# A change to a kernel

A Trainium2 kernel in raw Bass. Each change is traced through the code before it is run; then its result is given, and at the end why.

## The inputs

From the reference program:

~~~python
kernel_name = 'mk_decoder_postln_d2_seqx_r8_5cd9e2'
~~~

The reference program's inputs, by name, type and shape:

~~~text
x: float32 [32, 64, 128]
ctx_1024: float32 [32, 64, 128]
L0_attn_ln1_g: float32 [128]
L0_attn_ln1_b: float32 [128]
L0_attn_ln2_g: float32 [128]
L0_attn_ln2_b: float32 [128]
L0_attn_W1: float32 [128, 512]
L0_attn_b1: float32 [512]
L0_attn_W2: float32 [512, 128]
L0_attn_b2: float32 [128]
L0_xattn_Wq: float32 [128, 128]
L0_xattn_bq: float32 [128]
L0_xattn_Wk: float32 [128, 128]
L0_xattn_bk: float32 [128]
L0_xattn_Wv: float32 [128, 128]
L0_xattn_bv: float32 [128]
L0_xattn_Wo: float32 [128, 128]
L0_xattn_bo: float32 [128]
L0_ffn_wg: float32 [128, 8]
L0_ffn_w1: float32 [8, 128, 512]
L0_ffn_b1: float32 [8, 512]
L0_ffn_w2: float32 [8, 512, 128]
L0_ffn_b2: float32 [8, 128]
L1_attn_W_write: float32 [128, 128]
L1_attn_W_read: float32 [128, 128]
L1_attn_decay: float32 []
L1_attn_log_alpha: float32 []
L1_xattn_w: float32 [128]
L1_xattn_u: float32 [128]
L1_ffn_attention_mask: float32 [4, 1, 512, 512]
L1_ffn_position_ids: int32 [4, 512]
L1_ffn_router_w: float32 [128, 1]
L1_ffn_router_b: float32 [1]
L1_ffn_wq: float32 [128, 128]
L1_ffn_wk: float32 [128, 128]
L1_ffn_wv: float32 [128, 128]
L1_ffn_wo: float32 [128, 128]
L1_ffn_w1: float32 [128, 512]
L1_ffn_w2: float32 [512, 128]
L1_ffn_ln1: float32 [128]
L1_ffn_ln2: float32 [128]
~~~

## The kernel

This version passes the check below. Parts that the changes do not touch are left out, as marked.

~~~python
from contextlib import ExitStack
import numpy as np
import concourse.bass as bass
from concourse import mybir
F32 = mybir.dt.float32
BF16 = mybir.dt.bfloat16
I32 = mybir.dt.int32
U32 = mybir.dt.uint32
ALU = mybir.AluOpType
ACT = mybir.ActivationFunctionType
AX = mybir.AxisListType.X
B, S, D = 32, 64, 128
T = B * S
P = 128
NT = T // P
NQ = NT // 4
H, HD = 16, 8
HG = H // 4
F = 512
FC = F // P
# ... lines 21 to 23 left out
LN_EPS = 1e-5
RMS_EPS = 1e-6
NEG = -1e30
KEEP = int(0.125 * S)
NSEL = KEEP - 1
BPS = P // KEEP
NS = B // BPS
BT = NT // NS
VW = 2 * (HD + 1)
def constants():
# ... lines 34 to 57 left out
    own_k = p[:, None] % KEEP == np.arange(KEEP)[None]
# ... lines 59 to 74 left out
    at, cols = {}, []
# ... lines 76 to 80 left out
        at[name] = (n, a.shape[1])
# ... lines 82 to 85 left out
def build(nc, io):
    with ExitStack() as ctx:
# ... lines 88 to 93 left out
        work = sb("work", [NT, D])
# ... lines 95 to 97 left out
        q_diag = sb("q_diag", [NT, 2, P])
        k_comp = sb("k_comp", [NT, 2, S])
        v_pair = sb("v_pair", [B, H // 2, VW])
# ... lines 101 to 105 left out
        neg_cap = sb("neg_cap", [2, H])
# ... lines 107 to 110 left out
        stats = sb("stats", [NT, 6])
        mv = sb("mv", [NT, 2])
        var_e = sb("var_e", [NT])
        rstd = sb("rstd", [NT])
        neg_half = sb("neg_half", [NT])
        con = sb("con", [CONST.shape[1]])
        ident_bf = sb("ident_bf", [P], BF16)
        mask_bf = sb("mask_bf", [2, S], BF16)
# ... lines 119 to 132 left out
        hT_flat = hT[:, :, :, :].rearrange("p a f n -> p (a f n)")
# ... lines 134 to 139 left out
        wqkv = sb("wqkv", [3 * D])
        fwo = sb("fwo", [D])
        fw1 = sb("fw1", [F])
        fw2 = sb("fw2", [FC, D])
        slots_x = sb("slots_x", [2, NS, D])
        slot_x0, slot_x = slots_x[:, 0], slots_x[:, 1]
        wq_own = slots_x[:, :, :, :].rearrange("p a g d -> p (a g) d")
        slot_wp = sb("slot_wp", [5 * NS])
        out_row = sb("out_row", [NS], I32)
        slot_mask = sb("slot_mask", [NS, S])
        slot_s = sb("slot_s", [8])
# ... lines 151 to 200 left out
        FACTS_AT = NS * P
        slot_facts = routing[:, 1200:1200 + 2 * NS * KEEP].rearrange("p (g c k) -> p g c k", c=2, k=KEEP)
        def rope_z(g, which, half):
            at = 3072 + g * 512 + which * 256 + half * P
            return hT_flat[:, at:at + P]
        def scrap(i):
            return mw2[:, i // 4, i % 4]
# ... lines 208 to 215 left out
        def con_at(name):
            a, n = CONST_AT[name]
            return con[:, a:a + n]
        ident = con_at("ident")
# ... lines 220 to 224 left out
        bank = ctx.enter_context(nc.psum_tensor("bank", [P, 8, 512], F32))
# ... lines 226 to 248 left out
        class Chain:
            def __init__(self, eng, s):
                self.eng, self.s, self.n = eng, s, 0
            def mark(self, ins):
                self.n += 1
                ins.then_inc(self.s, 1)
                return self.n
            def wait(self, n):
                self.eng.wait_ge(self.s, n)
# ... lines 258 to 262 left out
        ATT = ("spread", "scores", "shifted", "exp", "transposed", "evacuated", "weighted", "taken", "max", "pad")
        att = {s: names(s, *ATT[:n]) for s, n in (("self", len(ATT) - 2), ("cross", len(ATT)), ("slots", len(ATT) - 2))}
# ... lines 265 to 267 left out
        ln = {s: {**norm_sems, "tiles": NT * i, "quads": NQ * i, "turns": NQ * (i - (i > 2))}
              for i, s in enumerate(("ln1", "ln3", "ln4", "ln5", "ln8"))}
# ... lines 270 to 287 left out
        s_sel = names("sel", "rms", "weights", "chosen", "rows", "sel", "half", "half_sb", "gathered", "unselected", "placed")
        s_slot = names("slot", "squares", "rms", "hn", "pe", "act", "angle", "trig", "rope", "keys", "values", "mask", "written", "seeded")
# ... lines 290 to 299 left out
        def att_spread(pool, s, n, before=None, after=None, mult=nc.gpsimd.tensor_tensor, first=0):
            hm = con_at("head_of_row")[:, None, :, None].to_broadcast([P, 2, HG, S])
            for i in range(first, n):
                if before:
                    before(i)
                if i >= 2:
                    pool.wait_ge(s["scores"], i - 1)
                mult(k_heads[:, i % 2], k_comp[:, i, :, None, :].to_broadcast([P, 2, HG, S]),
                                        hm, ALU.mult).then_inc(s["spread"], 1)
                if after:
                    after(i)
# ... lines 311 to 398 left out
        def att_dve(dve, s, n, pad, link, also=None, beside=None):
# ... lines 400 to 450 left out
        def ln_dve(dve, s, link, head, tail, lag=8):
# ... lines 452 to 463 left out
        def rstd_of(pool, s, q, link, eps=LN_EPS):
            t = 4 * q
            pool.wait_ge(s["stats"], s["tiles"] + t + 4)
            link(nc.gpsimd.tensor_scalar(var_e[:, t:t + 4], mv[:, t:t + 4, 1], eps, None, ALU.add))
            nc.gpsimd.tensor_tensor(rstd[:, t:t + 4], var_e[:, t:t + 4], neg_half[:, t:t + 4], ALU.pow).then_inc(s["rstd"], 1)
        def ln_pool(pool, s, link, eps=LN_EPS):
            for q in range(NQ):
                rstd_of(pool, s, q, link, eps)
        def keep(bk, n):
            for _ in range(n):
                nc.tensor.matmul(bank[:, bk, :], ident_bf[:, :], mask_bf[:, 0, None, :].to_broadcast([P, 8, S]),
                                 start=True, stop=True)
        def ln_pe(pe, s, quad, src, other=None, fill=0):
            banks = s.get("banks", (6, 7))
            bk = banks[quad % len(banks)] if other is None else other
# ... lines 479 to 505 left out
        def _(sp):
# ... lines 507 to 517 left out
            sp.dma_start(choice_rows[0:TOPK * T, :].rearrange("(n p) d -> p n d", p=P),
                         hT[:, 0, 0, None, 0:D].to_broadcast([P, TOPK * NT, D])).then_inc(s_moe["zeroed"], 16)
# ... lines 520 to 522 left out
            for q in range(NQ):
                sp.wait_ge(ln["ln4"]["y"], ln["ln4"]["tiles"] + 4 * q + 4)
# ... lines 525 to 533 left out
            for q in range(NQ):
                sp.wait_ge(s_sel["unselected"], q + 1)
                sp.dma_start(io["out"][:, 4 * q:4 * q + 4], x_side[:, 4 * q:4 * q + 4]).then_inc(s_out, 16)
            sp.wait_ge(s_out, 16 * NQ)
            sp.wait_ge(s_sel["placed"], 16 * NS)
            sp.wait_ge(stage_end, 4)
        @block.gpsimd
        def _(pool):
            link = Chain(pool, s_pool)
            tt, ts = nc.gpsimd.tensor_tensor, nc.gpsimd.tensor_scalar
# ... lines 544 to 550 left out
            def norm1(i):
# ... lines 552 to 554 left out
                if 0 <= t < NT:
                    pool.wait_ge(att["self"]["taken"], t + 1)
                    tt(work[:, t], work[:, t], x_tok[:, t], ALU.add).then_inc(s_norm1["summed"], 1)
# ... lines 558 to 563 left out
                if i % 4 == 2 and 0 <= q < NQ:
# ... lines 565 to 567 left out
                    tt(own, own, rows[:, 4:5].to_broadcast([P, 4, D]), ALU.add).then_inc(s_side, 1)
# ... lines 569 to 587 left out
            for q in range(NQ):
                if q == NQ - 1:
                    pool.wait_ge(s_oTs, NQ + 1)
                    tt(work[:, NT - 4:NT], work[:, NT - 4:NT], rows[:, 6:7].to_broadcast([P, 4, D]), ALU.add).then_inc(s_side, 1)
                rstd_of(pool, ln["ln4"], q, link)
            pool.wait_ge(s_r["rows"], 1)
            tt(rank_hot[:, 24:32], row_index_bf[:, None, :].to_broadcast([P, 8, P]),
               route("row_of", TOPK * NT)[:, 24:32, None].to_broadcast([P, 8, P]), ALU.subtract).then_inc(s_r["rows"], 1)
# ... lines 596 to 602 left out
            pool.wait_ge(s_r["slots"], 1)
            for e in range(AHEAD):
                fetch(e)
            pool.wait_ge(s_r["slots"], 2)
# ... lines 607 to 621 left out
            def rms_of_all(q):
                r = slice(4 * q, 4 * q + 4)
                square, plus, twice = (route(n, NT)[:, r] for n in ("square", "plus", "twice"))
                link(tt(square, rstd[:, r], rstd[:, r], ALU.mult))
                link.mark(ts(plus, square, -LN_EPS, 1 + RMS_EPS, ALU.mult, ALU.add))
                link(ts(twice, square, -LN_EPS, 1 + LN_EPS / 4, ALU.mult, ALU.add))
                both = routing[:, ROUTE["twice"]:ROUTE["twice"] + 2 * NT].rearrange("p (a n) -> p a n", n=NT)
                tt(w_pos[:, 0:2, r], both[:, :, r], neg_half[:, None, r].to_broadcast([P, 2, 4]), ALU.pow).then_inc(s_sel["rms"], 1)
            def unselected(q):
                pool.wait_ge(ln["ln7"]["y"], 4 * q + 4)
                pool.wait_ge(s_sel["rms"], q + 1)
                for t in range(4 * q, 4 * q + 4):
                    last = ts(x_side[:, t], x_tok[:, t], w_pos[:, 0, t:t + 1], None, ALU.mult)
                last.then_inc(s_sel["unselected"], 1)
            rstd_of(pool, ln["ln5"], 0, link)
            for w in range(NQ + 2):
                if 1 <= w <= NQ:
                    rstd_of(pool, ln["ln6"], w - 1, link, LN_EPS / 4)
                if w >= 2:
                    rstd_of(pool, ln["ln7"], w - 2, link)
                if w + 1 < NQ:
                    rstd_of(pool, ln["ln5"], w + 1, link)
                if w < 2:
                    add_first(w + 2)
                if w >= 2:
                    pool.wait_ge(ln["ln7"]["rstd"], w - 1)
                    rms_of_all(w - 2)
                if w >= NQ:
# ... lines 650 to 664 stand in the diff
                pool.wait_ge(s["y"], s["tiles"] + g + 1)
                nc.gpsimd.indirect_dma_start(
                    out=io["out"].rearrange("p t d -> (p t) d"),
                    out_offset=bass.IndirectOffsetOnAxis(ap=out_row[:, g:g + 1], axis=0),
                    in_=slot_out[:, g], in_offset=None).then_inc(s_sel["placed"], 16)
            end_stage(pool, 1)
        @block.tensor
        def _(pe):
            mm, tr = nc.tensor.matmul, nc.tensor.transpose
            def cols4(bk, j, n=P):
                return bank[:, bk, j * n:(j + 1) * n]
            pe.wait_ge(s_con, 16)
            pe.wait_ge(s_setup, 3)
            mb = lambda j: (lambda i: mask_bf[:, j, None, :].to_broadcast([P, 8, S]))
            def turn_first():
                pe.wait_ge(att["self"]["shifted"], NT - 1)
                ln_pe(pe, ln["ln1"], 0, x_side, 1)
            def hidden_self(q):
                pe.wait_ge(ln["ln1"]["yT_out"], q + 1)
                for f in range(FC):
                    if q >= 1:
                        pe.wait_ge(s_hT, FC * (q - 1) + f + 1)
                    mm(bank[:, f], aw1[:, f * P:(f + 1) * P], xT[:, q * 512:(q + 1) * 512], start=True, stop=True)\
# ... lines 688 to 697 left out
            tr(bank[:, 4, 2 * P:3 * P], rows[:, 6], ident).then_inc(s_r["fold"], 1)
            pe.wait_ge(att["self"]["taken"], NT)
# ... lines 700 to 718 left out
            for q in range(NQ):
# ... lines 720 to 724 left out
                if q == 0:
                    pe.wait_ge(s_r["folded"], 1)
                    mm(bank[:, 4, 3 * P:3 * P + E], wo_turned, with_x[:, P:], start=True, stop=True)
                    mm(bank[:, 4, 3 * P + E:3 * P + 2 * E], bo_turned, with_x[:, P:], start=True, stop=True).then_inc(s_r["fold"], 1)
                if q == NQ - 1:
                    ln_pe(pe, ln["ln3"], 1, x_tok)
                pe.wait_ge(s_hT, FC * q + FC)
                if q >= 1:
                    pe.wait_ge(ln["ln2"]["stats"], 4 * q)
# ... lines 734 to 755 left out
            def late_queries(i):
# ... lines 757 to 763 left out
                if i in LAST_TILES:
                    pe.wait_ge(att["cross"]["taken"], i - 3)
# ... lines 766 to 780 left out
            def turn_out(q):
                if q >= 2:
                    pe.wait_ge(s_oTs, q - 1)
                pe.wait_ge(att["cross"]["taken"], 4 * q + 4)
# ... lines 785 to 880 left out
            def weights(q):
                if q in (1, 3):
                    pe.wait_ge(s_sel["sel"], q)
# ... lines 884 to 888 left out
                last.then_inc(s_sel["weights"], 1)
            def spread_places(q):
                pe.wait_ge(s_sel["chosen"], 2 * q + 1)
                if q >= 1:
                    pe.wait_ge(s_sel["sel"], q)
                mm(told_bank, con_at("ones")[0:KEEP], row_slots(q), start=True, stop=True).then_inc(s_sel["rows"], 1)
            def gather_rows(q):
                pe.wait_ge(s_sel["sel"], q + 1)
                pe.wait_ge(s_sel["rms"], q + 1)
                tiles = range(4 * q, 4 * q + 4)
# ... lines 899 to 901 left out
                if q >= NQ - 2:
                    pe.wait_ge(s_rec["taken"], NQ)
# ... lines 904 to 909 left out
                last.then_inc(s_sel["gathered"], 1)
            def gather_facts(q):
                g = q // 2
                if q >= 1:
                    pe.wait_ge(s_sel["half_sb"], q)
                else:
                    pe.wait_ge(s_lin["taken"], NQ)
# ... lines 917 to 920 left out
                last.then_inc(s_sel["half"], 1)
                pe.wait_ge(s_sel["chosen"], 2 * q + 2)
                at = FACTS_AT + 2 * KEEP * g
                mm(bank[64 * (q % 2):64 * (q % 2) + 64, 3, at:at + 2 * KEEP], con_at("row_slots")[0:KEEP], row_facts(q),
                   start=True, stop=True).then_inc(s_sel["gathered"], 1)
# ... lines 926 to 928 left out
            def gather_mask(q):
                pe.wait_ge(s_sel["half_sb"], q + 1)
# ... lines 931 to 937 left out
            def sums(q, fill):
                if q >= 1:
                    pe.wait_ge(s_rec["taken"], q)
# ... lines 941 to 964 left out
            def reads(q):
                if q >= 1:
                    pe.wait_ge(s_lin["taken"], q)
# ... lines 968 to 974 left out
            for w in range(NQ + 2):
# ... lines 976 to 987 left out
                if 1 <= w <= NQ:
                    ln_pe(pe, ln["ln6"], w - 1, x_tok, fill=1)
# ... lines 990 to 995 left out
                    gather_mask(0)
                    gather_rows(1)
                    spread_places(2)
                    gather_facts(1)
                    gather_rows(2)
                if w >= 2:
                    ln_pe(pe, ln["ln7"], w - 2, x_tok, fill=2 if w <= NQ else 0)
            gather_facts(2)
            gather_mask(1)
            weights(3)
# ... lines 1006 to 1071 stand in the diff
            link = Chain(act, s_act)
            A, cp = nc.scalar.activation, nc.scalar.copy
            def norm1(t):
                act.wait_ge(s_norm1["shift"], t // 4 + 1)
                A(x_side[:, t], work[:, t], ACT.Identity, bias=var_e[:, t:t + 1], scale=rstd[:, t:t + 1])\
                    .then_inc(ln["ln1"]["y"], 1)
            def norm1_quad(q):
                for t in range(4 * q, 4 * q + 4):
                    norm1(t)
            def turned1(q, other=None):
                act.wait_ge(ln["ln1"]["yT"], q + 1)
                A(xT[:, q * 512:(q + 1) * 512], bank[:, 7 if other is None else other, :], ACT.Identity, bias=col("ln1_b"),
# ... lines 1084 to 1087 left out
            att_act(act, att["self"], NT, False, first_turned, also=lambda i: i >= 12 and norm1(i - 12), mask="band")
            norm1_quad(1)
            act.wait_ge(s_moe["zeroed"], 32)
            def keys_out(q):
                act.wait_ge(s_kv, q + 1)
                for g in (0, 1):
                    last = A(k_comp[:, 4 * q:4 * q + 4, g, :],
                             bank[:, 5, g * 256:(g + 1) * 256].rearrange("p (t s) -> p t s", s=S),
                             ACT.Identity, bias=cols[:, COL["bk"] + g:COL["bk"] + g + 1])
                last.then_inc(s_k_free, 1)
            for q in range(NQ):
                if q >= 2:
                    act.wait_ge(s_o, 4 * (q - 1))
                for f in range(FC):
                    act.wait_ge(s_h, FC * q + f + 1)
                    A(hT[:, q % 2, f], bank[:, f], ACT.Relu, bias=cols[:, COL["b1"] + f:COL["b1"] + f + 1]).then_inc(s_hT, 1)
# ... lines 1104 to 1130 left out
            def turned_out(q):
# ... lines 1132 to 1134 left out
                cp(masked(q), bank[:, q % 2]).then_inc(s_oTs, 1)
# ... lines 1136 to 1147 left out
            cp(tiles22(work[:, NT - 4:NT]), projection(NQ - 1)[:, :, :, 0:P]).then_inc(s_oTs, 1)
# ... lines 1149 to 1152 left out
            link.wait(off)
            A(rank_hot[:, 16:24], rank_hot[:, 16:24], ACT.Relu, bias=con_at("ones")[:, 0:1], scale=-1.0).then_inc(s_r["exp"], 1)
            norm_act("ln4", 3)
            act.wait_ge(s_r["gap"], 1)
            A(route("e", NT), route("e", NT), ACT.Exp).then_inc(s_r["exp"], 1)
            link(A(col("t"), col("decay"), ACT.Exp, scale=-1.0))
            A(col("t3"), col("log_alpha"), ACT.Exp).then_inc(s_lin["consts"], 1)
            A(col("ed"), col("w"), ACT.Exp, scale=-1.0)
            A(col("eg"), col("w"), ACT.Exp).then_inc(s_rec["rates"], 1)
# ... lines 1162 to 1164 left out
            A(decay[:, :], con_at("decay_steps"), ACT.Exp, scale=col("log_gamma")).then_inc(s_lin["consts"], 1)
            act.wait_ge(s_lin["w"], 1)
            cp(wcomb[:, 2 * P:3 * P], bank[:, 3, 0:P]).then_inc(s_lin["w_sb"], 1)
            act.wait_ge(s_lin["w"], 2)
            cp(wcomb[:, 3 * P:4 * P], bank[:, 2, 0:P]).then_inc(s_lin["w_sb"], 1)
            def input_out(e):
                act.wait_ge(s_moe["turned"], e + 1)
                if e >= 2:
                    act.wait_ge(s_mh, FC * (e - 1))
                cp(probs[:, e % 2, 0:512], bank[:, 6 + e % 2]).then_inc(s_moe["xT"], 1)
            input_out(0)
            for e in range(E):
                if e >= 2:
                    act.wait_ge(s_mo, e - 1)
                for f in range(FC):
                    act.wait_ge(s_mh, FC * e + f + 1)
                    A(hT[:, e % 2, f], bank[:, f], ACT.Relu, bias=mb1[:, e, f:f + 1]).then_inc(s_mhT, 1)
# ... lines 1182 to 1194 left out
            def half_out(q):
                act.wait_ge(s_sel["half"], q + 1)
                cp(half_sb(q), bank[:, 2, 0:P]).then_inc(s_sel["half_sb"], 1)
            act.wait_ge(s_r["slots"], 2)
            gate_second(0)
            gate_second(1)
            for w in range(NQ + 2):
# ... lines 1202 to 1206 left out
                if q >= 0:
                    act.wait_ge(s_rec["tok"], q + 1)
                    cp(work[:, 4 * q:4 * q + 4].rearrange("p t d -> p (t d)"), bank[:, 6]).then_inc(s_rec["taken"], 1)
                q = w
                if q < NQ:
# ... lines 1212 to 1214 left out
                    cp(values_sb(q), bank[:, 1]).then_inc(s_lin["v_sb"], 1)
# ... lines 1216 to 1218 left out
                if 0 <= q < NQ:
# ... lines 1220 to 1224 left out
                    A(seqs(rec_b(q, 2))[:, :, 2:S], seqs(k)[:, :, 1:S - 1], ACT.Exp, scale=-1.0).then_inc(s_rec["scan"], 1)
                    A(rec_b(q, 0), k, ACT.Exp).then_inc(s_rec["exp_k"], 1)
                    A(rec_b(q, 3), k, ACT.Exp, bias=col("u")).then_inc(s_rec["exp"], 1)
                if w == 1:
                    gate(3)
                if w >= NQ:
                    half_out(w - NQ)
                if w >= 2:
                    norm_act("ln7", w - 2)
                    ln_act(act, ln["ln7"], w - 2)
            half_out(2)
            act.wait_ge(s_sel["gathered"], 2 * NQ - 1)
            cp(hT_flat[:, 256:512], bank[:, 0, 0:NS * P]).then_inc(s_slot["act"], 1)
# ... lines 1238 to 1262 stand in the diff
            link = Chain(dve, s_dve)
            tt, ts, stt, cp = nc.vector.tensor_tensor, nc.vector.tensor_scalar, nc.vector.scalar_tensor_tensor, nc.vector.tensor_copy
            dve.wait_ge(s_con, 16)
            cp(ident_bf[:, :], ident).then_inc(s_setup, 1)
            a = CONST_AT["band"][0]
            cp(mask_bf[:, :, :].rearrange("p a n -> p (a n)"), con[:, a:a + 2 * S]).then_inc(s_setup, 1)
            s1, told = ln["ln1"], {}
            def norm1(i):
                t = i - 5
                if 0 <= t < NT:
                    dve.wait_ge(s_norm1["summed"], t + 1)
                    told[t] = link.mark(nc.vector.bn_stats(stats[:, t], work[:, t]))
                t = i - 6
                if 0 <= t < NT:
                    link.wait(told[t])
                    nc.vector.bn_aggr(mv[:, t], stats[:, t]).then_inc(s1["stats"], 1)
                q = (i - 12) // 4
                if i % 4 == 0 and 0 <= q < NQ:
                    r = slice(4 * q, 4 * q + 4)
                    dve.wait_ge(s1["rstd"], q + 1)
                    stt(var_e[:, r], mv[:, r, 0], -1.0, rstd[:, r], ALU.mult, ALU.mult).then_inc(s_norm1["shift"], 1)
# ... lines 1284 to 1286 left out
            att_dve(dve, att["self"], NT, False, link, norm1)
# ... lines 1288 to 1292 left out
            dve.wait_ge(s_r["fold"], 1)
            stt(with_x[:, P:], bank[:, 4, 0:E], -1.0 / P, wg[:, :], ALU.mult, ALU.add)
            cp(wo_turned, bank[:, 4, P:2 * P])
            cp(bo_turned, bank[:, 4, 2 * P:3 * P]).then_inc(s_r["folded"], 1)
            cp(with_x[:, 0:P], ident)
            cp(with_o[:, 0:P], wo[:, :])
            def told_quad(s, q, summed):
                tiles = range(4 * q, 4 * q + 4)
                n = []
                for t in tiles:
                    link.wait(summed[t % 4])
                    n.append(link.mark(nc.vector.bn_stats(stats[:, t], work[:, t])))
                for t in tiles:
                    link.wait(n[t % 4])
                    nc.vector.bn_aggr(mv[:, t], stats[:, t]).then_inc(s["stats"], 1)
            def sum_quad(q):
                tiles = range(4 * q, 4 * q + 4)
# ... lines 1310 to 1313 left out
                dve.wait_ge(ln["ln2"]["stats"], 4 * q + 4)
                return [link.mark(stt(work[:, t], work[:, t], mv[:, t, 0:1], rows[:, 2], ALU.subtract, ALU.mult)) for t in tiles]
            def second_norm(q, centred):
                tiles = range(4 * q, 4 * q + 4)
                dve.wait_ge(ln["ln2"]["rstd"], q + 1)
                n = []
                for t in tiles:
                    link.wait(centred[t % 4])
# ... lines 1322 to 1337 left out
            for q in range(NQ):
                values_out(q)
                if q == 0:
                    dve.wait_ge(s_r["fold"], 2)
                    cp(with_o[:, P:], bank[:, 4, 3 * P:3 * P + E])
                    cp(logit_bias, bank[:, 4, 3 * P + E:3 * P + 2 * E]).then_inc(s_r["folded"], 1)
# ... lines 1344 to 1364 left out
            def shift(s, q):
                r = slice(4 * q, 4 * q + 4)
                dve.wait_ge(s["rstd"], s["quads"] + q + 1)
                stt(var_e[:, r], mv[:, r, 0], -1.0, rstd[:, r], ALU.mult, ALU.mult).then_inc(s_shift, 1)
# ... lines 1369 to 1460 left out
            for e in range(E):
# ... lines 1462 to 1469 left out
                tt(expert_y(e), bank[:, 4 + e % 2].rearrange("p (t d) -> p t d", d=D),
                   mb2[:, e:e + 1].to_broadcast([P, 4, D]), ALU.add).then_inc(s_moe["out"], 1)
# ... lines 1472 to 1478 left out
            def told(s, q, n=None):
                if n:
                    link.wait(n)
                marks = [link.mark(nc.vector.bn_stats(stats[:, t], work[:, t])) for t in range(4 * q, 4 * q + 4)]
                for t in range(4 * q, 4 * q + 4):
                    link.wait(marks[t % 4])
                    nc.vector.bn_aggr(mv[:, t], stats[:, t]).then_inc(s["stats"], 1)
# ... lines 1486 to 1493 left out
            def experts_sum(q):
                dve.wait_ge(s_quad_in[q], 48)
                second = quad(k_comp, q).rearrange("p t g s -> p t (g s)")
                if q < 2:
# ... lines 1498 to 1500 left out
                    link.wait(n)
# ... lines 1502 to 1505 left out
            def mask_scores(q):
# ... lines 1507 to 1509 left out
                tt(masked(q).rearrange("p (t n) -> p t n", n=P), bank[:, 0].rearrange("p (t n) -> p t n", n=P),
                   decay[:, None, :].to_broadcast([P, 4, P]), ALU.mult).then_inc(s_lin["masked"], 1)
            def add_reads(q):
                dve.wait_ge(s_lin["read"], q + 1)
                stt(quad(work, q), bank[:, 2].rearrange("p (t n) -> p t n", n=P), col("half_alpha"), quad(x_tok, q),
                    ALU.mult, ALU.add).then_inc(s_lin["taken"], 1)
                dve.wait_ge(s_lin["taken"], q + 1)
                told(ln["ln6"], q)
            def recurrence(q):
# ... lines 1519 to 1525 left out
                keys = link.mark(tt(seqs(rec_b(q, 1))[:, :, 2:S], seqs(rec_b(q, 0))[:, :, 1:S - 1], seqs(c)[:, :, 1:S - 1], ALU.mult))
                link.wait(n)
# ... lines 1528 to 1531 left out
                link.wait(keys)
                nc.vector.tensor_tensor_scan(a, ed, rec_b(q, 1), 0.0, ALU.mult, ALU.add).then_inc(s_rec["sum"], 1)
            spread3 = lambda a: a[:, None, :].to_broadcast([KEEP, KEEP, KEEP])
            def choose(q):
                split = lambda a: a.rearrange("p (j k) -> p j k", k=KEEP)
                dve.wait_ge(s_sel["weights"], q + 1)
# ... lines 1538 to 1540 left out
                tt(split(row_slots(q)), spread3(row_at(q)), split(con_at("row_slots")[0:KEEP]), ALU.mult).then_inc(s_sel["chosen"], 1)
                ts(row_facts(q)[:, KEEP:], row_best(q), row_best(q)[:, KEEP - 1:KEEP], None, ALU.is_gt).then_inc(s_sel["chosen"], 1)
            def select(q):
                dve.wait_ge(s_sel["rows"], q + 1)
                at = 16 * KEEP * q
                tt(sel_pad[:, at:at + 16 * KEEP].rearrange("p (t f c) -> p t f c", f=4, c=2 * KEEP)[:, :, 0::3, :],
                   told_bank.rearrange("p (t f c) -> p t f c", f=2, c=2 * KEEP),
                   con_at("own_pos")[:, None, None, :].to_broadcast([P, 2, 2, 2 * KEEP]), ALU.is_equal).then_inc(s_sel["sel"], 1)
            experts_sum(0)
            for w in range(NQ + 2):
# ... lines 1551 to 1565 left out
                if w >= 2:
                    dve.wait_ge(s_rec["taken"], w - 1)
# ... lines 1568 to 1573 left out
                    experts_sum(3)
                if w == NQ + 1:
                    choose(2)
                    select(2)
                if w >= 2:
                    norm("ln7", w - 2)
                if w == 3:
                    choose(0)
                    select(0)
            nc.vector.memset(hT_flat[:, 3072:4096], 0.0)
            choose(3)
# ... lines 1585 to 1600 stand in the diff
            link(ts(k, ang, float(1 / (2 * np.pi)), 12582912.0, ALU.mult, ALU.add))
            link(ts(k, k, -12582912.0, None, ALU.add))
            link(stt(ang, k, -6.28125, ang, ALU.mult, ALU.add))
            link(stt(ang, k, float(-(2 * np.pi - 6.28125)), ang, ALU.mult, ALU.add))
            link(ts(ang, ang, 3.1415925, -3.1415925, ALU.min, ALU.max))
            link(stt(k, ang, -1.0, ang, ALU.mult, ALU.max))
            ts(k, k, -1.0, float(np.pi / 2), ALU.mult, ALU.add).then_inc(s_slot["angle"], 1)
# ... lines 1608 to 1626 stand in the diff
                cos = slot_trig[:, 1, g, None, :].to_broadcast([P, 2 * H, 4])
                part = lambda i: hT_flat[:, 2048 + i * 128:2048 + (i + 1) * 128]
                for i, (x, y) in enumerate(((lo, cos), (hi, sin), (hi, cos), (lo, sin))):
                    last = stt(part(4 * g + i).rearrange("p (h e) -> p h e", e=4), x, slot_wp[:, 3 * g:3 * g + 1], y, ALU.mult, ALU.mult)
                link(last)
                for b in (0, 1):
                    r = slice(64 * b, 64 * b + 64)
                    z = hT_flat[r, 3072 + g * 512:3072 + (g + 1) * 512].rearrange("p (y b h e) -> p y b h e", b=2, h=HG, e=HD)[:, :, b]
# ... lines 1635 to 1669 stand in the diff
    f = lambda n: np.asarray(i[n])
    x, c = f("x"), f("ctx_1024")
    a = {"const": CONST}
    a["x"] = x.reshape(NT, P, D).transpose(1, 0, 2)
    xr = x.reshape(NT, 2, S, 2, 2, 32).transpose(3, 1, 5, 0, 4, 2)
    a["k_self"] = xr.reshape(P, NT, 2, S)
    k = a["k_self"].reshape(2, 2, 32, NT, 2, S)
    q = np.zeros((2, 2, 32, NT, 2, 2, S), np.float32)
    for b in (0, 1):
        q[:, b, :, :, :, b] = k[:, b]
    a["q_self"] = q.reshape(P, NT, 2, P)
    v = np.zeros((2, S, B, H // 2, 2, HD + 1), np.float32)
    for h in (0, 1):
        v[h, :, :, :, h, 0:HD] = x.reshape(B, S, H // 2, 2, HD)[:, :, :, h].transpose(1, 0, 2, 3)
        v[h, :, :, :, h, HD] = 1.0
    a["v_self"] = v.reshape(P, B, H // 2, VW)
# ... lines 1686 to 1690 left out
    a["cols"] = np.concatenate([two("L0_xattn_bq"), two("L0_xattn_bk"), f("L0_attn_b1").reshape(FC, P).T,
# ... lines 1692 to 1696 left out
    a["L0_attn_W2"] = f("L0_attn_W2").reshape(FC, P, D).transpose(1, 0, 2)
# ... lines 1698 to 1710 left out
    mask = f("L1_ffn_attention_mask")[:, 0, :S, :S]
# ... lines 1712 to 1733 left out
~~~

## The check

Each version is built for the chip and then run in the instruction-level simulator with its race detector on. The run must end, and the outputs must be finite and agree with the reference within bounds. A version can fail by a data race, a semaphore race, a deadlock, NaN or inf, wrong values, a read of memory that it has not written, or a refusal by the build. The simulator fills memory that was never written with NaN and refuses most reads of bytes that still belong to an earlier tile. The race detector takes semaphore waits and drains, with what follows from them, as order. Queue order serves between TensorE's matmuls and transposes, except in the row-tile case below; on another engine it does not order a compute instruction's write after an earlier compute instruction's read, whatever the distance. It also counts as data races, when nothing orders them, two engines on one PSUM bank and 32-partition quadrant, reads included; two matmuls from different row tiles of one tiling mode into one bank and quadrant; and two Pool instructions in which different Q7 cores both read or both write the same 16 partitions, the cores being counted from each operand's start partition. A wait on an engine's compute instruction covers its earlier compute instructions. Most reads of SBUF or PSUM bytes last written under another tensor's name are refused, padding included.

## Change 1, to the kernel above

~~~diff
--- before.py
+++ after.py
@@ -650,15 +650,22 @@
                     unselected(w - NQ)
             unselected(NQ - 2)
             unselected(NQ - 1)
-            def rms(n):
-                pool.wait_ge(s_slot["squares"], n)
-                link(ts(slot_s[:, 2:4], slot_s[:, 0:2], 1.0 / D, RMS_EPS, ALU.mult, ALU.add))
-                tt(slot_s[:, 4:6], slot_s[:, 2:4], neg_half[:, 0:2], ALU.pow).then_inc(s_slot["rms"], 1)
-            rms(1)
+            def slot_keys_here(i):
+                pool.wait_ge(s_slot["keys"], i + 1)
+            att_spread(pool, att["slots"], NS, slot_keys_here)
+            def rms(g):
+                pool.wait_ge(s_slot["squares"], g + 1)
+                link(ts(slot_s[:, 2 + g:3 + g], slot_s[:, g:g + 1], 1.0 / D, RMS_EPS, ALU.mult, ALU.add))
+                tt(slot_s[:, 4 + g:5 + g], slot_s[:, 2 + g:3 + g], neg_half[:, 0:1], ALU.pow).then_inc(s_slot["rms"], 1)
             s = ln["ln8"]
-            pool.wait_ge(s["stats"], s["tiles"] + NS)
-            link(ts(var_e[:, 0:NS], mv[:, 0:NS, 1], LN_EPS, None, ALU.add))
-            tt(rstd[:, 0:NS], var_e[:, 0:NS], neg_half[:, 0:NS], ALU.pow).then_inc(s["rstd"], 1)
+            def slot_rstd(g):
+                pool.wait_ge(s["stats"], s["tiles"] + g + 1)
+                link(ts(var_e[:, g:g + 1], mv[:, g:g + 1, 1], LN_EPS, None, ALU.add))
+                tt(rstd[:, g:g + 1], var_e[:, g:g + 1], neg_half[:, 0:1], ALU.pow).then_inc(s["rstd"], 1)
+            for g in range(NS):
+                rms(g)
+            for g in range(NS):
+                slot_rstd(g)
             pool.wait_ge(s_out, 16 * NQ)
             pool.wait_ge(s_slot["mask"], 1)
             for g in range(NS):
@@ -1006,66 +1013,79 @@
             spread_places(3)
             gather(NQ - 1)
             gather_mask(NQ - 2)
-            keep(6, 3)
             pe.wait_ge(s_slot["act"], 1)
             for g in range(NS):
-                last = mm(bank[:, 6 + g, 0:2 * D], hT_flat[:, 256 + g * P:256 + (g + 1) * P], wqkv[:, 0:2 * D], start=True, stop=True)
-            last.then_inc(s_slot["pe"], 1)
+                mm(bank[:, 6 + g, 0:2 * D], hT_flat[:, 256 + g * P:256 + (g + 1) * P], wqkv[:, 0:2 * D], start=True, stop=True)\
+                    .then_inc(s_slot["pe"], 1)
             for g in range(NS):
                 tr(cols4(3, g), hT_flat[:, 256 + g * P:256 + (g + 1) * P], ident)
             gather_mask(NQ - 1).then_inc(s_sel["gathered"], 1)
             for g in range(NS):
                 last = mm(cols4(5, g), hT_flat[:, 256 + g * P:256 + (g + 1) * P], wqkv[:, 2 * D:3 * D], start=True, stop=True)
             last.then_inc(s_slot["pe"], 1)
+            def slot_mask_here(g):
+                pe.wait_ge(s_slot["mask"], g + 1)
+                for bk in (2 * g, 2 * g + 1):
+                    mm(bank[:, bk, :], ident_bf[:, :], mask_bf[:, 0, None, :].to_broadcast([P, 8, S]), start=True, stop=True)\
+                        .then_inc(s_slot["written"], 1)
+            def slot_keys(g):
+                pe.wait_ge(s_slot["rope"], g + 1)
+                pe.wait_ge(*((s_slot["mask"], 1) if g == 0 else (s_slot["keys"], 1)))
+                for half in (0, 1):
+                    tr(cols4(4, 2 * g + half), rope_z(g, 0, half), ident)
+                    last = mm(cols4(6, 4 + 2 * g + half, S), rope_z(g, 1, half), con_at("fold"), start=True, stop=True)
+                last.then_inc(s_slot["pe"], 1)
             pe.wait_ge(s_slot["act"], 2)
             for g in range(NS):
                 for b in (0, 1):
                     last = mm(cols4(5, 2 * g + b), con_at(f"dup{b}"), hT_flat[:, 512 + g * P:512 + (g + 1) * P], start=True, stop=True)
-            pe.wait_ge(s_slot["mask"], 1)
-            for bk in range(2 * NS):
-                mm(bank[:, bk, :], ident_bf[:, :], mask_bf[:, 0, None, :].to_broadcast([P, 8, S]), start=True, stop=True)\
-                    .then_inc(s_slot["written"], 1)
-            keep(4, 10)
-            pe.wait_ge(s_slot["rope"], 1)
-            for g in range(NS):
-                for half in (0, 1):
-                    tr(cols4(4, 2 * g + half), rope_z(g, 0, half), ident)
-                    last = mm(cols4(7, 4 + 2 * g + half, S), rope_z(g, 1, half), con_at("fold"), start=True, stop=True)
             last.then_inc(s_slot["pe"], 1)
-            keep(6, 6)
+            slot_keys(0)
+            slot_mask_here(0)
+            keep(2, 5)
+            slot_keys(1)
+            slot_mask_here(1)
             def slot_queries(i):
-                pe.wait_ge(s_slot["keys"], 1)
+                pe.wait_ge(s_slot["keys"], i + 1)
                 pe.wait_ge(s_slot["seeded"], 2 * i + 2)
+            def turn_slots(g):
+                pe.wait_ge(att["slots"]["taken"], g + 1)
+                tr(bank[:, g, 0:P], work[:, g], ident).then_inc(s_slot["pe"], 1)
+            def slots_beside(k):
+                if k == 1:
+                    turn_slots(0)
             att_pe(pe, att["slots"], NS, None, None, False, slot_queries,
-                   lambda i: pe.wait_ge(s_slot["values"], 1), fill=(0, 3, 10))
-            keep(5, 4)
-            pe.wait_ge(att["slots"]["taken"], NS)
-            for g in range(NS):
-                last = tr(cols4(7, g), work[:, g], ident)
-            last.then_inc(s_slot["pe"], 1)
+                   lambda i: pe.wait_ge(s_slot["values"], 1), slots_beside, fill=(0, 3, 8))
+            def slots_out(g):
+                pe.wait_ge(s_slot["act"], 3 + g)
+                mm(bank[:, 2 + g, 0:P], hT_flat[:, g * P:(g + 1) * P], fwo[:, :], start=True, stop=True).then_inc(s_slot["pe"], 1)
+            def turn_normed(g):
+                pe.wait_ge(s_slot["hn"], g + 1)
+                tr(bank[:, g, P:2 * P], hT_flat[:, g * P:(g + 1) * P], ident).then_inc(s_slot["pe"], 1)
+            def slots_hidden(g):
+                pe.wait_ge(s_slot["act"], 5 + g)
+                for f in range(FC):
+                    last = mm(cols4(4 + g, f), fw1[:, f * P:(f + 1) * P], hT_flat[:, 256 + g * P:256 + (g + 1) * P], start=True, stop=True)
+                last.then_inc(s_slot["pe"], 1)
+            def slots_ffn(g):
+                pe.wait_ge(s_slot["act"], 7 + g)
+                for f in range(FC):
+                    at = 1024 + g * 512 + f * P
+                    last = mm(bank[:, 2 + g, P:2 * P], hT_flat[:, at:at + P], fw2[:, f], start=f == 0, stop=f == FC - 1)
+                last.then_inc(s_slot["pe"], 1)
+            slots_out(0)
             keep(5, 2)
-            pe.wait_ge(s_slot["act"], 3)
-            for g in range(NS):
-                last = mm(cols4(7, 2 + g), hT_flat[:, g * P:(g + 1) * P], fwo[:, :], start=True, stop=True)
-            last.then_inc(s_slot["pe"], 1)
-            keep(5, 12)
-            pe.wait_ge(s_slot["hn"], 1)
-            for g in range(NS):
-                last = tr(cols4(0, g), hT_flat[:, g * P:(g + 1) * P], ident)
-            last.then_inc(s_slot["pe"], 1)
+            turn_slots(1)
+            keep(5, 1)
+            slots_out(1)
+            keep(5, 6)
+            turn_normed(0)
+            slots_hidden(0)
+            turn_normed(1)
             keep(5, 2)
-            pe.wait_ge(s_slot["act"], 4)
-            for f in range(FC):
-                last = mm(bank[:, 1 + f // 2, (f % 2) * 256:(f % 2 + 1) * 256], fw1[:, f * P:(f + 1) * P], hT_flat[:, 256:512],
-                          start=True, stop=True)
-            last.then_inc(s_slot["pe"], 1)
-            keep(5, 5)
-            pe.wait_ge(s_slot["act"], 5)
-            for g in range(NS):
-                for f in range(FC):
-                    at = 1024 + f * 256 + g * P
-                    last = mm(cols4(3, g), hT_flat[:, at:at + P], fw2[:, f], start=f == 0, stop=f == FC - 1)
-            last.then_inc(s_slot["pe"], 1)
+            slots_hidden(1)
+            slots_ffn(0)
+            slots_ffn(1)
             end_stage(pe, 1)
         @block.scalar
         def _(act):
@@ -1238,25 +1258,40 @@
             half_out(NQ - 1)
             act.wait_ge(s_slot["angle"], 1)
             A(slot_trig[:, :, :, :], slot_angle[:, :, :, :], ACT.Sin).then_inc(s_slot["trig"], 1)
-            act.wait_ge(s_slot["pe"], 2)
+            act.wait_ge(s_slot["pe"], 3)
             for g in range(NS):
                 last = A(hT_flat[:, 512 + g * P:512 + (g + 1) * P], bank[:, 5, g * D:(g + 1) * D], ACT.Copy,
                          scale=slot_wp[:, 3 * g:3 * g + 1])
             last.then_inc(s_slot["act"], 1)
-            for bk in range(2 * NS):
-                act.wait_ge(s_slot["written"], bk + 1)
-                cp(bank[:, bk, :].rearrange("p (h k) -> p h k", k=S), slot_mask[:, bk // 2, None, :].to_broadcast([P, 8, S]))\
-                    .then_inc(s_slot["seeded"], 1)
-            act.wait_ge(s_slot["pe"], 3)
-            cp(q_diag[:, 0:NS].rearrange("p t g n -> p (t g n)"), bank[:, 4])
-            cp(k_comp[:, 0:NS].rearrange("p t g n -> p (t g n)"), bank[:, 7, 4 * S:]).then_inc(s_slot["keys"], 1)
+            def slot_keys_out(g):
+                act.wait_ge(s_slot["pe"], 5 + g)
+                cp(q_diag[:, g].rearrange("p g n -> p (g n)"), bank[:, 4, 2 * g * P:2 * (g + 1) * P])
+                cp(k_comp[:, g].rearrange("p g n -> p (g n)"), bank[:, 6, (4 + 2 * g) * S:(6 + 2 * g) * S]).then_inc(s_slot["keys"], 1)
+            def slot_mask_out(g):
+                for bk in (2 * g, 2 * g + 1):
+                    act.wait_ge(s_slot["written"], bk + 1)
+                    cp(bank[:, bk, :].rearrange("p (h k) -> p h k", k=S), slot_mask[:, g, None, :].to_broadcast([P, 8, S]))\
+                        .then_inc(s_slot["seeded"], 1)
+            slot_keys_out(0)
+            slot_mask_out(0)
+            for h in (0, 1):
+                r = slice(64 * h, 64 * h + 64)
+                last = cp(v_pair[r, 0:2 * NS, :, h * (HD + 1):h * (HD + 1) + HD],
+                          bank[r, 5].rearrange("p (j a h e) -> p j a h e", a=H // 2, h=2, e=HD)[:, :, :, h])
+            last.then_inc(s_slot["values"], 1)
+            slot_keys_out(1)
+            slot_mask_out(1)
             att_act(act, att["slots"], NS, False)
-            act.wait_ge(s_slot["pe"], 4)
-            cp(hT_flat[:, 0:256], bank[:, 7, 0:256]).then_inc(s_slot["act"], 1)
-            act.wait_ge(s_slot["pe"], 6)
-            cp(hT_flat[:, 256:512], bank[:, 0, 0:256]).then_inc(s_slot["act"], 1)
-            act.wait_ge(s_slot["pe"], 7)
-            A(hT_flat[:, 1024:2048], bank[:, 1:3, :].rearrange("p a n -> p (a n)"), ACT.Gelu_apprx_tanh).then_inc(s_slot["act"], 1)
+            for g, n in ((0, 7), (1, 9)):
+                act.wait_ge(s_slot["pe"], n)
+                cp(hT_flat[:, g * P:(g + 1) * P], bank[:, g, 0:P]).then_inc(s_slot["act"], 1)
+            A(neg_cap[:, 0, 0:1], con_at("ones")[:, 0:1], ACT.Gelu_apprx_tanh)
+            for g, n in ((0, 11), (1, 13)):
+                act.wait_ge(s_slot["pe"], n)
+                cp(hT_flat[:, 256 + g * P:256 + (g + 1) * P], bank[:, g, P:2 * P]).then_inc(s_slot["act"], 1)
+            for g, n in ((0, 12), (1, 14)):
+                act.wait_ge(s_slot["pe"], n)
+                A(hT_flat[:, 1024 + g * 512:1536 + g * 512], bank[:, 4 + g], ACT.Gelu_apprx_tanh).then_inc(s_slot["act"], 1)
             end_stage(act, 1)
         @block.vector
         def _(dve):
@@ -1585,16 +1620,6 @@
             select(3)
             dve.wait_ge(s_sel["gathered"], 2 * NQ - 1)
             link(cp(slot_wp[:, 0:3 * NS], bank[:, 1, 0:3 * NS]))
-            def squares_of(src):
-                for g in range(NS):
-                    last = stt(scrap(g + 4 * (src is slot_x)), src[:, g], 1.0, src[:, g], ALU.mult, ALU.mult,
-                               accum_out=slot_s[:, g:g + 1])
-                last.then_inc(s_slot["squares"], 1)
-            def scaled(src, n):
-                dve.wait_ge(s_slot["rms"], n)
-                for g in range(NS):
-                    last = ts(hT_flat[:, g * P:(g + 1) * P], src[:, g], slot_s[:, 4 + g:5 + g], None, ALU.mult)
-                last.then_inc(s_slot["hn"], 1)
             ang, k = slot_angle[:, 0], slot_angle[:, 1]
             for g in range(NS):
                 link(ts(ang[:, g], con_at("inv_freq"), slot_wp[:, 3 * g + 1:3 * g + 2], None, ALU.mult))
@@ -1608,19 +1633,9 @@
             of = slot_wp[:, 3 * NS:].rearrange("p (g c) -> p g c", c=2)
             weight = lambda g: of[:, g, 0:1]
             cp(out_row[:, :], slot_wp[:, 0:3 * NS].rearrange("p (g c) -> p g c", c=3)[:, :, 2])
-            dve.wait_ge(s_sel["gathered"], 2 * NQ + 1)
-            cp(slot_x0[:, :, :].rearrange("p g d -> p (g d)"), bank[:, 3, 0:NS * D])
-            link(tt(slot_facts, bank[:, 3, FACTS_AT:FACTS_AT + 2 * KEEP * NS].rearrange("p (g c k) -> p g c k", c=2, k=KEEP),
-                    con_at("own_k").rearrange("p (c k) -> p c k", k=KEEP)[:, None].to_broadcast([P, NS, 2, KEEP]), ALU.mult))
-            link(nc.vector.tensor_reduce(slot_wp[:, 3 * NS:], slot_facts.rearrange("p g c k -> p (g c) k"), AX, ALU.add))
-            tt(slot_mask[:, :, :].rearrange("p g (a k) -> p g a k", k=4 * KEEP),
-               bank[:, 4, 0:4 * KEEP * NS].rearrange("p (g k) -> p g k", g=NS)[:, :, None, :]
-               .to_broadcast([P, NS, 2, 4 * KEEP]),
-               con_at("slot_block").rearrange("p (a k) -> p a k", k=4 * KEEP)[:, None].to_broadcast([P, NS, 2, 4 * KEEP]),
-               ALU.add).then_inc(s_slot["mask"], 1)
             dve.wait_ge(s_slot["trig"], 1)
-            dve.wait_ge(s_slot["pe"], 1)
-            for g in range(NS):
+            def rope(g):
+                dve.wait_ge(s_slot["pe"], g + 1)
                 qk = bank[:, 6 + g, 0:2 * D].rearrange("p (h e) -> p h e", e=HD)
                 lo, hi = qk[:, :, 0:4], qk[:, :, 4:8]
                 sin = slot_trig[:, 0, g, None, :].to_broadcast([P, 2 * H, 4])
@@ -1635,35 +1650,46 @@
                     pr = lambda i: part(4 * g + i)[r].rearrange("p (y h e) -> p y h e", h=HG, e=4)
                     tt(z[:, :, :, 0:4], pr(0), pr(1), ALU.subtract)
                     last = tt(z[:, :, :, 4:8], pr(2), pr(3), ALU.add)
-            last.then_inc(s_slot["rope"], 1)
-            dve.wait_ge(s_slot["pe"], 3)
-            for h in (0, 1):
-                r = slice(64 * h, 64 * h + 64)
-                last = cp(v_pair[r, 0:2 * NS, :, h * (HD + 1):h * (HD + 1) + HD],
-                          bank[r, 5].rearrange("p (j a h e) -> p j a h e", a=H // 2, h=2, e=HD)[:, :, :, h])
-            last.then_inc(s_slot["values"], 1)
-            dve.wait_ge(s_slot["keys"], 1)
-            att_spread(dve, att["slots"], NS, mult=tt)
+                last.then_inc(s_slot["rope"], 1)
+            rope(0)
+            dve.wait_ge(s_sel["gathered"], 2 * NQ + 1)
+            tt(slot_mask[:, :, :].rearrange("p g (a k) -> p g a k", k=4 * KEEP),
+               bank[:, 4, 0:4 * KEEP * NS].rearrange("p (g k) -> p g k", g=NS)[:, :, None, :]
+               .to_broadcast([P, NS, 2, 4 * KEEP]),
+               con_at("slot_block").rearrange("p (a k) -> p a k", k=4 * KEEP)[:, None].to_broadcast([P, NS, 2, 4 * KEEP]),
+               ALU.add).then_inc(s_slot["mask"], 1)
+            rope(1)
+            cp(slot_x0[:, :, :].rearrange("p g d -> p (g d)"), bank[:, 3, 0:NS * D])
+            tt(slot_facts, bank[:, 3, FACTS_AT:FACTS_AT + 2 * KEEP * NS].rearrange("p (g c k) -> p g c k", c=2, k=KEEP),
+               con_at("own_k").rearrange("p (c k) -> p c k", k=KEEP)[:, None].to_broadcast([P, NS, 2, KEEP]), ALU.mult)\
+                .then_inc(s_slot["mask"], 1)
+            dve.wait_ge(s_slot["mask"], 2)
+            link(nc.vector.tensor_reduce(slot_wp[:, 3 * NS:], slot_facts.rearrange("p g c k -> p (g c) k"), AX, ALU.add))
+            link(ts(of[:, :, 1], of[:, :, 1], -1.0, 2.0, ALU.mult, ALU.add))
             att_dve(dve, att["slots"], NS, False, link)
-            dve.wait_ge(s_slot["pe"], 5)
-            link(tt(slot_x[:, :, :].rearrange("p g d -> p (g d)"), bank[:, 7, 256:512], slot_x0[:, :, :].rearrange("p g d -> p (g d)"), ALU.add))
-            squares_of(slot_x)
-            scaled(slot_x, 1)
-            link(ts(of[:, :, 1], of[:, :, 1], -1.0, 2.0, ALU.mult, ALU.add))
+            def add_attention(g, n):
+                dve.wait_ge(s_slot["pe"], n)
+                link(tt(slot_x[:, g], bank[:, 2 + g, 0:P], slot_x0[:, g], ALU.add))
+                stt(scrap(g), slot_x[:, g], 1.0, slot_x[:, g], ALU.mult, ALU.mult, accum_out=slot_s[:, g:g + 1])\
+                    .then_inc(s_slot["squares"], 1)
+            def scaled(g):
+                dve.wait_ge(s_slot["rms"], g + 1)
+                ts(hT_flat[:, g * P:(g + 1) * P], slot_x[:, g], slot_s[:, 4 + g:5 + g], None, ALU.mult).then_inc(s_slot["hn"], 1)
+            add_attention(0, 8)
+            add_attention(1, 10)
+            scaled(0)
             kept = [link.mark(ts(slot_x0[:, g], slot_x0[:, g], of[:, g, 1:2], None, ALU.mult)) for g in range(NS)]
-            dve.wait_ge(s_slot["pe"], 8)
-            link(tt(slot_x[:, :, :].rearrange("p g d -> p (g d)"), bank[:, 3, 0:256], slot_x[:, :, :].rearrange("p g d -> p (g d)"), ALU.add))
+            scaled(1)
+            s = ln["ln8"]
             link.wait(kept[-1])
-            m = [link.mark(stt(work[:, g], slot_x[:, g], weight(g), slot_x0[:, g], ALU.mult, ALU.add)) for g in range(NS)]
-            s = ln["ln8"]
+            for g, n in ((0, 15), (1, 16)):
+                dve.wait_ge(s_slot["pe"], n)
+                link(tt(slot_x[:, g], bank[:, 2 + g, P:2 * P], slot_x[:, g], ALU.add))
+                link(stt(work[:, g], slot_x[:, g], weight(g), slot_x0[:, g], ALU.mult, ALU.add))
+                link(nc.vector.bn_stats(stats[:, g], work[:, g]))
+                nc.vector.bn_aggr(mv[:, g], stats[:, g]).then_inc(s["stats"], 1)
             for g in range(NS):
-                link.wait(m[g])
-                m[g] = link.mark(nc.vector.bn_stats(stats[:, g], work[:, g]))
-            for g in range(NS):
-                link.wait(m[g])
-                nc.vector.bn_aggr(mv[:, g], stats[:, g]).then_inc(s["stats"], 1)
-            dve.wait_ge(s["rstd"], s["quads"] + 1)
-            for g in range(NS):
+                dve.wait_ge(s["rstd"], s["quads"] + g + 1)
                 ts(slot_out[:, g], work[:, g], mv[:, g, 0:1], rstd[:, g:g + 1], ALU.subtract, ALU.mult).then_inc(s["y"], 1)
             end_stage(dve, 1)
 def lay_out(i):
~~~

### Trace

1. Hunks in order.
- Pool: `att_spread` for the slots moves here behind `keys`. `rms` and the ln8 `rstd` become per slot, with two increments each of `rms` and `rstd`.
- PE: `pe` increments split per slot. `slot_keys` uses banks 4 and 6, `slot_mask_here` banks 0 to 3, the turns and normed turns banks 0 and 1, the projection and FFN outputs banks 2 and 3, the hidden layers banks 4 and 5. `turn_slots(0)` runs inside `att_pe`.
- ACT: per-slot key and mask copies, the `v_pair` copy from bank 5, a dummy Gelu into `neg_cap`, per-slot evacuations.
- DVE (first hunk): `squares_of` and `scaled` removed.
- DVE (second): the gathered rows, facts and mask move; `rope` becomes a function.
- DVE (third): `rope(0)`, mask, `rope(1)`, rows, facts; then the per-slot tail.

2. Count of `s_slot["pe"]`. The QK products give 1 and 2, the values product 3. The dup products keep the context line `last.then_inc(s_slot["pe"], 1)`, giving 4. `slot_keys` gives 5 and 6, `turn_slots(0)` 7, `slots_out(0)` 8, `turn_slots(1)` 9, `slots_out(1)` 10, `turn_normed(0)` 11, `slots_hidden(0)` 12, `turn_normed(1)` 13, `slots_hidden(1)` 14, the FFNs 15 and 16. ACT waits for 3, 5+g, 7, 9, 11, 13, 12, 14. DVE waits for g+1, 8, 10, 15, 16. Each matches its producer. All increments come from PE in program order, so no wait has two possible suppliers.

3. Count of `act`. The row copy gives 1, the scaled copy 2, the attention copies 3 and 4, the normed copies 5 and 6, the Gelus 7 and 8. PE waits 3+g, 5+g and 7+g. Can `slots_ffn(0)` block? It needs 7; ACT gets there after `pe` 13 and 12, both issued before it. `slots_hidden(1)` needs 6, which needs 13, issued before it. No cycle.

4. Front-end cycle between PE and DVE? `slot_keys(0)` needs `rope` 1 and `mask` 1. DVE reaches them with `pe` 1 and `gathered` 9, both earlier on PE. `slot_keys(1)` needs `rope` 2 (from `pe` 2) and `keys` 1 (from `pe` 5). `slot_mask_here(1)` needs `mask` 2, which follows `rope(1)` on DVE and waits on nothing newer. This runs through.

5. Bank 6 now holds the fold products in columns 256 to 511, while slot 0's QK is at 0 to 255. Does PE write beside a DVE read? `pe.wait_ge(s_slot["rope"], g + 1)` puts `rope(0)`'s reads first; `rope(1)` reads bank 7, which this stretch of PE leaves alone. For g = 1 the ACT read of bank 6 precedes `keys` 1. Clear.

6. Bank 4. The mask gather is read by the DVE add that increments `mask` to 1, and `slot_keys(0)` waits for it. ACT copies columns 0:256 before `keys` 1, then PE writes 256:512. The pieces `2 * g * P` to `2 * (g + 1) * P` fit `q_diag[:, g]`, 256 values. `(4 + 2 * g) * S` gives 256:384 and 384:512, 128 values for `k_comp[:, g]`.

7. Banks 0 to 3 for the masks. Bank 0's ACT read precedes `act` 1; bank 1's DVE read of `slot_wp` precedes `mask` 1. Bank 2 under `keep(2, 5)`: the last `half_out` precedes the `half_sb` wait of `gather_mask(3)`. Bank 3 is read by the row copy and the facts multiply, the latter raising `mask` to 2, and `slot_mask_here(1)` waits for 2. ACT seeds bank bk only after `written` bk+1, so PE is already on another bank. The full-bank start product sets every bit, so later accumulation keeps ACT's mask.

8. `v_pair` on ACT reads bank 5. `slot_keys_out(0)` waited for `pe` 5, past the dup products at 4. The operand has partition plus three free dims and stays fp32. Could PE write bank 5 meanwhile? The printed PE code up to `att_pe` writes 2, 4, 6, 0, 1, 3. Inside `att_pe`, slot 0's transposes need its exp, later in ACT order than the values copy. Slot 1's scores need `keys` 2, also later. The first fill is 0; the bank of the other fills is in left-out lines, so that place stays unseen.

9. Pool spread. `slot_keys_here` waits for `keys` i+1, which follows ACT's `k_comp[:, i]` copy. Pool's operands are in SBUF. The earlier PE reads of `k_heads` precede `pe` 5 in PE order, hence `keys`. DVE's `att_dve` no longer has a spread before it, and PE sees `spread` from Pool only. Pool reaches its `squares` waits after spreading, so DVE is not starved.

10. `turn_slots(0)` during slot 1 waits for `taken` 1 and writes bank 0, where slot 0's scores were consumed. Is k = 1 late enough that `weighted` of slot 0 has been issued? The body of `att_pe` is left out; nothing printed contradicts it. Slot 1's scores belong in seeded banks 2 and 3, apart from bank 0. `slots_out(0)` writes bank 2 after `att_pe`, when slot 1's exp has fed its transposes.

11. Tail banks. ACT reads bank 0 columns 0:P before `act` 3; `turn_normed(0)` follows. Bank 1 is covered by `act` 4. DVE's read of bank 2 precedes `squares`, `rms` and `hn` 1, which PE awaits before the FFN; bank 3 likewise with `hn` 2. `keep(5, 2)` precedes `slots_hidden(1)` in queue order on TensorE, and ACT reads bank 5 only after `pe` 14.

12. Same-engine hazards on DVE. `scaled(g)` reads `slot_x[:, g]`, later overwritten by the residual add. Queue order alone is not enough, yet `hn` g+1, then PE, then `pe` 15 or 16 orders them. `scaled(0)` overwrites `hT_flat[:, 0:128]` after `slots_out(0)` read it, through `pe` 8. `work[:, g]` was transposed at 7 and 9. `kept` rewrites `slot_x0` after linked adds, and `link.wait(kept[-1])` precedes the combination. The facts reduce waits for `mask` 2; the flip of `of` is linked.

13. Pool tail: `squares` g+1 covers the accumulator of slot g, and the columns 2+g and 4+g are distinct. ln8 `stats` rises per slot, `rstd` waits are `quads` + g + 1, and `out_row` was copied before `mask` 1. The dummy Gelu writes `neg_cap` after `pe` 9, thus after `taken` 2 and any earlier DVE use; its input is the initialised `ones`. `scrap(0)` and `scrap(1)` land in `mw2[:, 0]`, whose expert products finished well before.

14. Weighing: no printed line gives a fault. The riskiest new access is ACT's bank 5 read while PE starts attention, with slot 0's transposes held by the exp behind it; unseen fills and the k = 1 position are the remaining risk. The expectation is that the version passes.

Verdict before the run: it passes the check (chance of passing: 75 in 100).

### Result

The version passed the check. It also gave the right result on a Trainium2 chip.

## Why change 1 passed

A near version failed with a data race:

~~~text
PsumBankConflict: PSUM bank conflict (core 0): PE WRITE(bank) and the earlier DVE READ(bank) both use PSUM bank 4, partitions 0-31, and nothing orders them: the earlier instruction is DVE instruction #693 and engine PE is only synchronized with DVE instructions through #692.
Prior Instruction I-5232 : DVE TensorTensor wait:S[sel_gathered]>=9 out=[dt.float32@slot_mask_set:[[128, 128], [1, 128]]] in=[dt.float32@bank_set+2048:[[4096, 128], [32, 2], [0, 2], [1, 32]], dt.float32@con_set+2437:[[2761, 128], [0, 2], [1, 64]]] op=AluOpType.add  update:S[slot_mask]++1
[cut]
~~~

From that version to this one:

~~~diff
--- before.py
+++ after.py
@@ -1031,9 +1031,8 @@
             def slot_keys(g):
                 pe.wait_ge(s_slot["rope"], g + 1)
-                if g == 1:
-                    pe.wait_ge(s_slot["keys"], 1)
+                pe.wait_ge(*((s_slot["mask"], 1) if g == 0 else (s_slot["keys"], 1)))
                 for half in (0, 1):
                     tr(cols4(4, 2 * g + half), rope_z(g, 0, half), ident)
-                    last = mm(cols4(6 + g, 4 + half, S), rope_z(g, 1, half), con_at("fold"), start=True, stop=True)
+                    last = mm(cols4(6, 4 + 2 * g + half, S), rope_z(g, 1, half), con_at("fold"), start=True, stop=True)
                 last.then_inc(s_slot["pe"], 1)
             pe.wait_ge(s_slot["act"], 2)
@@ -1044,5 +1043,5 @@
             slot_keys(0)
             slot_mask_here(0)
-            keep(3, 5)
+            keep(2, 5)
             slot_keys(1)
             slot_mask_here(1)
@@ -1076,13 +1075,13 @@
                 last.then_inc(s_slot["pe"], 1)
             slots_out(0)
-            keep(7, 2)
+            keep(5, 2)
             turn_slots(1)
-            keep(7, 1)
+            keep(5, 1)
             slots_out(1)
-            keep(7, 6)
+            keep(5, 6)
             turn_normed(0)
             slots_hidden(0)
             turn_normed(1)
-            keep(7, 2)
+            keep(5, 2)
             slots_hidden(1)
             slots_ffn(0)
@@ -1268,5 +1267,5 @@
                 act.wait_ge(s_slot["pe"], 5 + g)
                 cp(q_diag[:, g].rearrange("p g n -> p (g n)"), bank[:, 4, 2 * g * P:2 * (g + 1) * P])
-                cp(k_comp[:, g].rearrange("p g n -> p (g n)"), bank[:, 6 + g, 4 * S:6 * S]).then_inc(s_slot["keys"], 1)
+                cp(k_comp[:, g].rearrange("p g n -> p (g n)"), bank[:, 6, (4 + 2 * g) * S:(6 + 2 * g) * S]).then_inc(s_slot["keys"], 1)
             def slot_mask_out(g):
                 for bk in (2 * g, 2 * g + 1):
@@ -1287,5 +1286,5 @@
                 act.wait_ge(s_slot["pe"], n)
                 cp(hT_flat[:, g * P:(g + 1) * P], bank[:, g, 0:P]).then_inc(s_slot["act"], 1)
-            A(scrap(0)[:, 0:1], con_at("ones")[:, 0:1], ACT.Gelu_apprx_tanh)
+            A(neg_cap[:, 0, 0:1], con_at("ones")[:, 0:1], ACT.Gelu_apprx_tanh)
             for g, n in ((0, 11), (1, 13)):
                 act.wait_ge(s_slot["pe"], n)
~~~

The tightest place is PSUM bank 4. DVE reads the gathered mask there, `bank[:, 4, 0:4 * KEEP * NS]`, in the add that raises `s_slot["mask"]` to 1. PE's `tr(cols4(4, 2 * g + half), ...)` then overwrites the same bank. `rope(0)` stands before that add on DVE, so `pe.wait_ge(s_slot["rope"], g + 1)` with g = 0 cannot cover it. The line that does is `pe.wait_ge(*((s_slot["mask"], 1) if g == 0 else (s_slot["keys"], 1)))`.

The near version had only the rope wait for g = 0. Its message names the pair: a PE write against DVE #693, the add with `update:S[slot_mask]++1` on bank 4, with PE synchronized only through #692. That #692 is the increment ending `rope(0)` is likely.

The deciding rule is in the message and the PSUM page: two engines on one bank and quadrant need an order, and the page has the chip raise a collision when they meet. For g = 1, `keys` 1 follows ACT's copy out of bank 4.

The near version also differed in `keep(3, 5)`, which followed `slot_mask_here(0)`'s wait for `mask` 1. DVE's row and facts reads of bank 3 come after that increment, so nothing there ordered them. `keep(2, 5)` avoids that bank. Its message does not reach that pair.

The trace in hindsight. The forecast was right. Step 6 decided it: the mask add's read of bank 4 precedes `mask` 1, and `slot_keys(0)` waits for that. The near run confirms the edge is needed. The `pe` count of 16, the `act` count of 8 and `gathered` 9 recount correctly. Steps 8 and 10 rested on left-out `att_pe` lines (the fill bank, the place of k = 1), and step 13 partly on unseen uses of `neg_cap` and `mw2`. The pass settles these doubts for the checker; the chip run shows a right result.

To carry over. When a PE write into a shared PSUM bank is moved ahead of a mask or seed phase, check that its wait covers the last read of that bank by the other engine, since a semaphore raised earlier in that engine's order does not.
